# A change to a kernel

A Trainium2 kernel in raw Bass. Each change is traced through the code before it is run; then its result is given, and at the end why.

## The inputs

From the reference program:

~~~python
kernel_name = 'mk_perceiver_d2_seqx_r4_4dc64f'
~~~

The reference program's inputs, by name, type and shape:

~~~text
x: float32 [16, 64, 256]
ctx_1024: float32 [16, 1601, 256]
L0_xattn_Wq: float32 [256, 256]
L0_xattn_bq: float32 [256]
L0_xattn_Wk: float32 [256, 256]
L0_xattn_bk: float32 [256]
L0_xattn_Wv: float32 [256, 256]
L0_xattn_bv: float32 [256]
L0_attn_in_proj_w: float32 [1024, 256]
L0_attn_in_proj_b: float32 [1024]
L0_attn_conv_w: float32 [512, 1, 4]
L0_attn_conv_b: float32 [512]
L0_attn_x_proj_w: float32 [48, 512]
L0_attn_dt_proj_w: float32 [512, 16]
L0_attn_dt_proj_b: float32 [512]
L0_attn_A_log: float32 [512, 16]
L0_attn_D_param: float32 [512]
L0_attn_out_proj_w: float32 [256, 512]
L0_attn_out_proj_b: float32 [256]
L0_ffn_W_fc: float32 [1024, 256]
L0_ffn_W_proj: float32 [256, 1024]
L1_xattn_Wq: float32 [256, 256]
L1_xattn_bq: float32 [256]
L1_xattn_Wk: float32 [256, 256]
L1_xattn_bk: float32 [256]
L1_xattn_Wv: float32 [256, 256]
L1_xattn_bv: float32 [256]
L1_xattn_Wo: float32 [256, 256]
L1_xattn_bo: float32 [256]
L1_attn_Wq: float32 [256, 256]
L1_attn_bq: float32 [256]
L1_attn_Wk: float32 [256, 256]
L1_attn_bk: float32 [256]
L1_attn_Wv: float32 [256, 256]
L1_attn_bv: float32 [256]
L1_attn_Wo: float32 [256, 256]
L1_attn_bo: float32 [256]
L1_attn_Wtq: float32 [2, 256]
L1_attn_btq: float32 [2]
L1_attn_Wfq: float32 [256, 2]
L1_attn_bfq: float32 [256]
L1_ffn_gate_w: float32 [256, 8]
L1_ffn_gate_b: float32 [8]
L1_ffn_w1: float32 [8, 256, 256]
L1_ffn_b1: float32 [8, 256]
L1_ffn_w2: float32 [8, 256, 256]
L1_ffn_b2: float32 [8, 256]
~~~

## The kernel

This version passes the check below. Parts that the changes do not touch are left out, as marked.

~~~python
from contextlib import ExitStack
import numpy as np
import concourse.bass as bass
from concourse import mybir
F32 = mybir.dt.float32
F32R = mybir.dt.float32r
BF16 = mybir.dt.bfloat16
U32 = mybir.dt.uint32
ALU = mybir.AluOpType
ACT = mybir.ActivationFunctionType
AX = mybir.AxisListType
P = 128
B, L, D = 16, 64, 256
LK = 1601
TOK = B * L
TILES = TOK // P
KD = D // P
HALF = 512
EPS = 1e-5
# ... lines 20 to 26 stand in the diff
FF = 1024
FM = FF // P
H, DH = 16, 16
HG = P // DH
DV = DH + 1
E, TOPK = 8, 2
COLS = {}
_n = 0
for _name, _w in (("bq0", 2), ("bk0", 2), ("inb", 8), ("convw", 16), ("convb", 4), ("dtb", 4),
                  ("dpar", 4), ("alog", 64), ("bq5", 2), ("bk5", 2), ("b1", 16)):
    COLS[_name] = (_n, _w)
    _n += _w
NCOLS = _n
# ... lines 40 to 43 left out
def tools(nc, ctx):
    def sb(name, shape, dt=F32):
        return ctx.enter_context(nc.sbuf_tensor(name, shape, dt))
    def ps(name, shape=(P, HALF), dt=F32):
        return ctx.enter_context(nc.psum_tensor(name, list(shape), dt))
    def sem(name):
        return ctx.enter_context(nc.semaphore(name))
    return sb, ps, sem
def col(k, name, i=0):
    a, _ = COLS[name]
    return k.cols[:, a + i:a + i + 1]
def rowvec(k, name):
    return k.rows[:, ROWV[name], :]
def tile_stats(e, k, t):
    pick = (lambda a: a[:, t, :]) if isinstance(t, int) else (lambda a: a[:, bass.ds(t, 1), :].squeeze(1))
    return e.bn_stats(pick(k.stats), pick(k.x))
def load_columns(e, k, i, r, at=slice(0, LK), done=None):
    e.dma_start(k.cT[r][:, :, :, at], k.ctxT[2 * i:2 * i + 2, :, at].rearrange("b (c p) n -> p b c n", p=P)
                ).then_inc(done or k.s_dT[r], 16)
def load_rows(e, k, i, r):
# ... lines 64 to 72 stand in the diff
def project_in(e, k, n, dst, parts=range(KD)):
    c, h = n % CH, n // CH % 2
    at = (n // (2 * CH) * CH + c) * P
    for kt in parts:
        i = e.matmul(dst, k.w_in[:, kt, at:at + P], k.xT[:, kt, h * HALF:(h + 1) * HALF], start=kt == 0, stop=kt == 1)
    return i
def xb(k, n):
    if n % 4 >= 2:
        return k.xz[:, n % 2, :]
    t = 4 * (n // 4) + 2 * (n % 2)
    return k.xn[:, t:t + 2, :].rearrange("p t d -> p (t d)")
def cross_attention(nc, k, first_loads, columns, constants, loads):
    scale = 1.0 / float(D) ** 0.5
    with ExitStack() as ctx:
        sb, ps, sem = tools(nc, ctx)
# ... lines 88 to 93 left out
        qkT = sb("qkT", [P, KD, TOK])
        qbk = sb("qbk", [P, TILES])
        cT, cN, cR, s_dT, s_dN = k.cT, k.cN, k.cR, k.s_dT, k.s_dN
        prob = [sb(f"prob{r}", [P, LK]) for r in range(2)]
        pT = sb("pT", [P, ROWS + 1, P])
# ... lines 99 to 103 left out
        on = sb("on", [P, D])
        onT = sb("onT", [P, KD, P])
        S = ps("S", [P, 4 * HALF])
        tps = [ps(f"ptp{i}") for i in range(2)]
# ... lines 108 to 137 left out
        s_x0 = sem("a_x0")
        s_t0 = sem("a_t0")
        s_e0 = sem("a_e0")
        s_st = sem("a_st")
        s_ln = sem("a_ln")
        s_sd = sem("a_sd_ready")
        s_xn = sem("a_xn")
        s_tn = sem("a_tn")
        s_xT = sem("a_xT")
        s_in = sem("a_in")
        s_xb = sem("a_xb")
        block = ctx.enter_context(nc.Block())
# ... lines 150 to 158 stand in the diff
            load_rows(e, k, 0, 0)
            load_rest(e, k, 0, 0)
            e.dma_start(k.wv0[:, :, :], k.w_v0.rearrange("(c p) n -> p c n", p=P)).then_inc(k.s_wv, 16)
            for i in range(2, TILES + 1):
                if i < TILES:
                    e.wait_ge(s_sc, i - 1)
                    load_columns(e, k, i, i % 2)
                if i >= 3:
                    e.wait_ge(s_pv, i - 2)
                load_rows(e, k, i - 1, (i - 1) % 2)
                load_rest(e, k, i - 1, (i - 1) % 2)
            loads(e)
        @block.tensor
        def _(e):
# ... lines 173 to 181 left out
            def fold_query_bias():
                for m in range(KD):
                    for c in range(KD):
                        i = e.matmul(tps[1][:, m:m + 1], k.wk0T[:, c, m * P:(m + 1) * P], col(k, "bq0", c),
                                     start=c == 0, stop=c == 1)
                i.then_inc(s_fold, 1)
            def fold():
                e.wait_ge(s_fs, 1)
                for r in range(KD):
                    for c in range(KD):
                        i = e.matmul(tps[0][:, r * D:(r + 1) * D], wqT[:, c, r * P:(r + 1) * P], k.wk0T[:, c, :],
# ... lines 193 to 199 left out
            def turn_tokens(g, dst):
                for u, t in enumerate(GROUPS[g]):
                    e.wait_ge(s_x0, t + 1)
                    for c in range(KD):
                        i = e.transpose(dst[:, (2 * u + c) * P:(2 * u + c + 1) * P],
                                        prob[t // 4][:, (t % 4) * D + c * P:(t % 4) * D + (c + 1) * P], k.ident[:, :])
                i.then_inc(s_t0, 1)
            def project(g, dst):
                a, n = GROUPS[g][0] * P, len(GROUPS[g]) * P
                e.wait_ge(s_e0, g + 1)
                for m in range(KD):
                    for c in range(KD):
                        if g == 0 and m == 0 and c == 0:
                            e.wait_ge(s_fs, 3)
                        i = e.matmul(dst[m], wqk[:, c, m * P:(m + 1) * P], k.xT[:, c, a:a + n], start=c == 0, stop=c == 1)
                    i.then_inc(s_pp, 1)
            def turn(i, g):
# ... lines 217 to 223 stand in the diff
                r = i % 2
                if i == 0 and chunks[0] == 0:
                    e.wait_ge(k.s_d0, 16)
                else:
                    e.wait_ge(s_dT[r], 16 * (i // 2 + 1))
                e.wait_ge(s_ex, i)
                for c in chunks:
                    w = SC_W[c]
                    for kt in range(KD):
                        for b in range(2):
                            q = i * P + 64 * b
                            j = e.matmul(S[64 * b:64 * b + 64, c * HALF:c * HALF + w], qkT[:, kt, q:q + 64],
                                         cT[r][:, b, kt, c * HALF:c * HALF + w], start=kt == 0, stop=kt == 1)
                if 3 in chunks:
                    j.then_inc(s_sc, 1)
            def values(i, g):
                r = i % 2
                e.wait_ge(s_te, 4 * i + g + 1)
# ... lines 242 to 251 stand in the diff
            def weighted(i):
                e.wait_ge(s_on, i + 1)
                if i:
                    e.wait_ge(s_xa, i)
                for c in range(KD):
                    j = e.transpose(X[:, c * P:(c + 1) * P], on[:, c * P:(c + 1) * P], k.ident[:, :])
                j.then_inc(s_ot, 1)
            def project_out(i):
                e.wait_ge(s_oe, i + 1)
                if i == 0:
                    e.wait_ge(k.s_wv, 16)
                for c in range(KD):
                    j = e.matmul(X[:, D:2 * D], onT[:, c, :], k.wv0[:, c, :], start=c == 0, stop=c == 1)
                j.then_inc(s_wv, 1)
            def turn_normed(n):
                dst = (bank[0], bank[1], tps[0], tps[1])[n]
# ... lines 268 to 303 left out
            project(1, side(tps[1], P))
            project(2, side(tps[0], 2 * P))
            turn_tokens(3, O)
            e.wait_ge(s_qa, 3)
            turn_tokens(4, tps[1])
# ... lines 309 to 352 left out
        def _(e):
            def keep_turned():
                e.wait_ge(s_fold, 1)
                e.activation(wqT[:, :, 0:D], O[:, :].rearrange("p (c n) -> p c n", c=KD), ACT.Copy).then_inc(s_fs, 1)
            def keep_bias():
                e.wait_ge(s_fold, 2)
                e.activation(qcol, tps[1][:, 0:KD], ACT.Copy).then_inc(s_fs, 1)
            def keep_fold():
                e.wait_ge(s_fold, 3)
                e.activation(wqk[:, :, :], tps[0][:, :].rearrange("p (c n) -> p c n", c=KD), ACT.Copy).then_inc(s_fs, 1)
# ... lines 363 to 367 left out
            def softmax(i):
# ... lines 369 to 371 left out
                e.activation(prob[i % 2][:, :], S[:, 0:LK], ACT.Exp, bias=nbias[:, :], scale=scale,
                             accum_out=total[i % 2][:, :]).then_inc(s_ex, 1)
            def root(g):
                ts = slice(NORMED[g][0], NORMED[g][-1] + 1)
                e.wait_ge(s_ln, 3 * g + 2)
                e.activation(sd[:, ts], veps[:, ts], ACT.Sqrt).then_inc(s_sd, 1)
            def move_normed(n):
                e.wait_ge(s_tn, n + 1)
                src = (bank[0], bank[1], tps[0][:, :], tps[1][:, :])[n]
                e.activation(k.xT[:, :, 2 * n * P:(2 * n + 2) * P].rearrange("p c (u n) -> p c u n", u=2),
                             src.rearrange("p (u c n) -> p c u n", u=2, c=KD), ACT.Copy).then_inc(s_xT, 1)
            def root_first(f):
                ts = slice(FIRST[f][0], FIRST[f][-1] + 1)
                e.wait_ge(s_n0, 4 * f + 3)
                e.activation(sd[:, ts], veps[:, ts], ACT.Sqrt).then_inc(s_r0, 1)
            def move_first(g, src):
                a, u = GROUPS[g][0] * P, len(GROUPS[g])
                e.wait_ge(s_t0, g + 1)
                e.activation(k.xT[:, :, a:a + u * P].rearrange("p c (u n) -> p c u n", u=u),
                             src.rearrange("p (u c n) -> p c u n", u=u, c=KD), ACT.Copy).then_inc(s_e0, 1)
# ... lines 392 to 405 left out
            move(1, 0, tps[1][:, 0:P])
            move(1, 1, tps[1][:, P:2 * P])
            softmax(0)
            move_first(3, O[:, :])
            move_first(4, tps[1][:, :])
            move(3, 0, bank[0][:, 0:2 * P])
            move(3, 1, bank[0][:, 2 * P:4 * P])
            for i in range(1, TILES + 2):
                if i >= 2:
# ... lines 415 to 417 left out
                    e.activation(onT[:, :, :], X[:, 0:D].rearrange("p (c n) -> p c n", c=KD), ACT.Copy
# ... lines 419 to 437 left out
        def _(e):
            def statistics(f):
                ts = FIRST[f]
                hs = slice(ts[0], ts[-1] + 1)
# ... lines 442 to 451 left out
            def normalise_first(f):
                ts = FIRST[f]
                hs = slice(ts[0], ts[-1] + 1)
# ... lines 455 to 457 left out
                for t in ts:
                    e.tensor_scalar(prob[t // 4][:, (t % 4) * D:(t % 4 + 1) * D], k.x[:, t, :], mv[:, t, 0:1], rstd[:, t:t + 1],
# ... lines 460 to 474 left out
            def key_bias(half):
                at = slice(4 * half, 4 * half + 4)
                xs = prob[half][:, 0:4 * D].rearrange("p (t d) -> p t d", d=D)
                if half == 0:
                    e.wait_ge(s_fold, 4)
                    e.tensor_copy(qconst, X[:, D:D + 1]).then_inc(s_qr, 1)
                e.wait_ge(s_t0, (3, 5)[half])
                e.tensor_tensor(xs, xs, X[:, 0:D].unsqueeze(1).to_broadcast([P, 4, D]), ALU.mult).then_inc(s_qr, 1)
                e.wait_ge(s_qr, 2 * half + 2)
                e.reduce_sum(qraw[:, at], xs, AX.X).then_inc(s_qr, 1)
                e.wait_ge(s_qr, 2 * half + 3)
                e.tensor_scalar(qbk[:, at], qraw[:, at], qconst, scale, ALU.add, ALU.mult).then_inc(s_q0, 1)
            def evacuate(i, g):
                e.wait_ge(s_tp, 4 * i + g + 1)
# ... lines 489 to 495 stand in the diff
                e.wait_ge(s_sc, i + 1)
                e.reduce_max(mx[:, :], S[:, 0:LK], AX.X).then_inc(s_m1, 1)
                e.wait_ge(s_m1, i * 2 + 1)
                e.wait_ge(s_q0, 1 + i // 4)
                e.tensor_scalar(full_max[:, :], mx[:, :], scale, qbk[:, i:i + 1], ALU.mult, ALU.add
                                ).then_inc(s_m1, 1)
                e.wait_ge(s_m1, i * 2 + 2)
                e.wait_ge(s_ex, i)
                e.tensor_scalar(nbias[:, :], full_max[:, :], -1.0, qbk[:, i:i + 1], ALU.mult, ALU.add
                                ).then_inc(s_mx, 1)
            def deviations(g):
                ts = slice(NORMED[g][0], NORMED[g][-1] + 1)
# ... lines 508 to 513 left out
            def normalise(g):
                ts = slice(NORMED[g][0], NORMED[g][-1] + 1)
# ... lines 516 to 532 left out
            move(2, 0, tps[0][:, 0:2 * P])
            move(2, 1, tps[0][:, 2 * P:4 * P])
# ... lines 535 to 578 left out
def load_states(e, m, g):
    h = UNITS[2 * g // DS][0]
    n = 2 * g % DS
    rows = m.b_dram[h, n:n + 2, :].rearrange("n t -> (n t)")
    e.dma_start(m.bs[g % SLOTS][:, :, :].rearrange("p n t -> p (n t)"),
                rows.unsqueeze(0).to_broadcast([P, 2 * HALF])).then_inc(m.s_bs[g % SLOTS], 16)
def mamba(nc, k, m, loads):
    with ExitStack() as ctx:
        sb, ps, sem = tools(nc, ctx)
# ... lines 588 to 592 left out
        S = [k.xn[:, 4:8, :].rearrange("p t d -> p (t d)")] + [k.w_in[:, i, :] for i in range(2)]
# ... lines 594 to 596 left out
        T = ps("T", [P, 2 * HALF])
# ... lines 598 to 638 left out
        block = ctx.enter_context(nc.Block())
# ... lines 640 to 664 left out
        def _(e):
            loads(e)
            for h in range(2):
# ... lines 668 to 671 left out
                e.dma_start(m.b_dram[h], m.rows[B_AT:B_AT + DS, h * HALF:(h + 1) * HALF]).then_inc(s_bd, 16)
# ... lines 673 to 680 left out
        def _(e):
            def add_parts(c):
                e.wait_ge(s_fa, ac_at["ln", c // 2])
                e.wait_ge(s_rz, FIRST_POSITIVE.index(c) + 1)
                hs = slice(0, HALF)
                e.tensor_tensor(m.delta[:, c, hs], m.delta[:, c, hs], m.du[:, c, hs], ALU.add).then_inc(s_dup, 1)
            def steps_by_input(h, c):
# ... lines 688 to 691 left out
                hs = slice(h * HALF, (h + 1) * HALF)
# ... lines 693 to 721 left out
        def _(e):
# ... lines 723 to 746 left out
            def keep_rows(h):
                e.wait_ge(s_fp, pe_at["xj", h])
                e.activation(m.rows[:, h * HALF:(h + 1) * HALF], xq[h], ACT.Copy).then_inc(s_fa, 1)
# ... lines 750 to 819 left out
            def weigh(s, b):
# ... lines 821 to 823 left out
                for q in (2 * b, 2 * b + 1):
                    if q < 3 or not on_dve(s):
                        i = e.activation(weighed[s % 2][:, q * Q:(q + 1) * Q], T[:, q * Q:(q + 1) * Q], ACT.Copy,
# ... lines 827 to 829 left out
            e.activation(qT, Y[:, 0:HALF], ACT.Copy).then_inc(s_wt, 1)
            e.wait_ge(s_fp, pe_at["wT", 1])
            e.activation(kTb[:, :, 0:D], Y[:, HALF:2 * HALF].rearrange("p (c n) -> p c n", c=KD), ACT.Copy).then_inc(s_wt, 1)
            e.wait_ge(s_fp, pe_at["vo", 0])
            e.activation(vT, T[:, HALF:2 * HALF], ACT.Copy).then_inc(s_vo, 1)
# ... lines 835 to 838 left out
            e.activation(k.w5[0][:, :, :], qk[:, :, 0:D], ACT.Copy)
            e.activation(k.w5v[:, :, D + 2], qk[:, :, D], ACT.Copy)
            e.activation(k.bq5[:, :], Y[:, qk_at:qk_at + KD], ACT.Copy)
            e.activation(k.btq[:, 2:3], Y[:, qk_at + KD:qk_at + KD + 1], ACT.Copy).then_inc(s_qt, 1)
            e.wait_ge(s_fp, pe_at["vo", 1])
            e.activation(k.wfq[0:1, :], spare[0:1, 0:D], ACT.Copy)
            e.activation(k.w5v[:, :, 0:D], T[:, HALF:2 * HALF].rearrange("p (c n) -> p c n", c=KD), ACT.Copy).then_inc(s_vo, 1)
            def last_gates(c0):
                for c in (c0, c0 + 1):
# ... lines 848 to 864 left out
        def _(e):
# ... lines 866 to 880 left out
            def keep_rows():
                e.wait_ge(s_fp, pe_at["xj", 1])
                e.tensor_copy(m.rows[:, HALF:2 * HALF], xq[1]).then_inc(s_xe, 1)
# ... lines 884 to 888 left out
            def add_parts(c):
                e.wait_ge(s_fa, ac_at["ln", 2])
                e.wait_ge(s_rz, 2 * CH)
                hs = slice(HALF, 2 * HALF)
# ... lines 893 to 980 left out
        def _(e):
            def share_of_input(u, j, part=None):
                h, cp = UNITS[u]
                c = 2 * cp + j
                w = slice(0, HALF) if part is None else slice(part * Q, (part + 1) * Q)
# ... lines 986 to 1038 left out
            def dt_proj(h):
# ... lines 1040 to 1045 left out
                for c in range(CH):
                    at = slice(2 * DS * c, 2 * DS * c + DTR)
                    i = e.matmul(dq[c], k.w_dt[at, :], m.rows[at, h * HALF:(h + 1) * HALF], start=True, stop=True)
# ... lines 1049 to 1063 left out
            e.wait_ge(k.s_w5, k.n_w5)
# ... lines 1065 to 1072 left out
            for t in range(TILES):
                i = e.transpose(T[:, t * 2 * DS:(t + 1) * 2 * DS], m.rows[32:64, t * P:(t + 1) * P], k.ident[32:64, 32:64])
# ... lines 1075 to 1135 left out
SPAN = 32
HC = H * SPAN // P
LEAD = 3
def ffn_and_heads(nc, k):
    beta, thr, spikes = 0.9, 1.0, 5
    scale = float(DH) ** -0.5
    with ExitStack() as ctx:
        sb, ps, sem = tools(nc, ctx)
# ... lines 1144 to 1173 left out
        on = sb("hon", [P, D])
# ... lines 1175 to 1179 left out
        S = k.banks
        T = [ps(f"hT{i}") for i in range(2)]
# ... lines 1182 to 1212 left out
        block = ctx.enter_context(nc.Block())
# ... lines 1214 to 1218 left out
        first = slice(0, HT)
# ... lines 1220 to 1229 left out
        pe_steps = [("out", 2), ("t2", 0), ("t2", 1), *fc(0), ("t2", 2), ("out", 3), ("cb", 0), ("pr", 0), ("kp", 0),
                    ("cb", 1), *fc(1), ("t2", 3), ("vp", 0), ("pr", 1), *fc(2), ("t3", 0), ("kp", 1), ("pr", 2), *fc(3), ("t3", 1),
                    ("pr", 3), ("vp", 1), ("t3", 2), ("kp", 2), ("vp", 2), ("kp", 3), ("vp", 3), ("t3", 3),
                    ("qp",), ("row",), ("qk", 0), ("sum",), ("reT",), ("sumsq",), ("qk", 1), ("pf", 0), ("pf", 1)]
        ac_steps = [("r2", 1), ("x2", 0), ("x2", 1), ("r2", 2), *sq(0), ("x2", 2), ("cv", 0), ("r2", 3), ("y", 0),
                    *sq(1), ("r3", 0), ("x2", 3), ("v", 0), ("y", 1), *sq(2), ("x3", 0), ("r3", 1), ("y", 2), *sq(3), ("x3", 1),
                    ("r3", 2), ("y", 3), ("v", 1), ("x3", 2), ("v", 2), ("v", 3), ("r3", 3), ("x3", 3),
                    ("nrm",), ("qk", 0), ("reT",), ("qk", 1), ("std",)]
# ... lines 1238 to 1259 left out
        def _(e):
# ... lines 1261 to 1291 left out
            def first_layer(q):
                tok = slice(q * QT, (q + 1) * QT)
# ... lines 1294 to 1371 left out
            def scores(t, part):
# ... lines 1373 to 1380 left out
                for c in range(HC):
                    for j in (part, part + 2):
                        rows, h = slice(j * SPAN, j * SPAN + DH), j * HC + c
                        for b in range(2):
                            i = e.matmul(S[t % 2][64 * b:64 * b + 64, h * L:(h + 1) * L], qT[t % 4][rows, c, 64 * b:64 * b + 64],
                                         kT[t % 4][rows, c, 64 * b:64 * b + 64], start=part == 0 and c == 0, stop=False,
# ... lines 1387 to 1475 left out
            def phases(g):
                e.wait_ge(k.s_w5, k.n_w5)
# ... lines 1478 to 1485 left out
            def project_phase(m, g):
                e.wait_ge(s_sm, TILES - 1 + m)
                tok = slice(g * QT, (g + 1) * QT)
# ... lines 1489 to 1492 left out
            def turn_phases():
# ... lines 1494 to 1497 left out
                done(j, "reT")
            def project_turned(g):
                ac("reT")
                for u in range(2):
                    t = 2 * g + u
                    j = e.matmul((ROW, QK[0])[g][:, u * D:(u + 1) * D], k.reT[:, t * P:(t + 1) * P], k.wfq[:, :],
# ... lines 1504 to 1576 left out
        def _(e):
# ... lines 1578 to 1580 left out
            def root2(q):
                ts = slice(2 * q, 2 * q + 2)
                ve("ep2", q)
                done(e.activation(sd2[:, ts], veps2[:, ts], ACT.Sqrt), "r2", q)
            def move_turned2(q):
                pe("t2", q)
                done(e.activation(k.xT[:, :, 2 * q * P:(2 * q + 2) * P].rearrange("p c (u n) -> p c u n", u=2),
                                  normed[q][:, :].rearrange("p (u c n) -> p c u n", u=2, c=KD), ACT.Copy), "x2", q)
# ... lines 1589 to 1599 left out
            def move_y(q):
# ... lines 1601 to 1603 left out
                done(e.activation(y[q % 2][:, :], yp[q % 2], ACT.Copy), "y", q)
            def move_values(p):
# ... lines 1606 to 1608 left out
                done(e.activation(k.vx[:, 2 * p:2 * p + 2, :, 0:DH], T[0][:, :].rearrange("p (u h d) -> p u h d", u=2, d=DH),
                                  ACT.Copy), "v", p)
            def root3(q):
                ts = slice(2 * q, 2 * q + 2)
                ve("ep3", q)
                done(e.activation(sd3[:, ts], veps3[:, ts], ACT.Sqrt), "r3", q)
            def move_normed3(q):
                pe("t3", q)
                done(e.activation(k.xT[:, :, 2 * q * P:(2 * q + 2) * P].rearrange("p c (u n) -> p c u n", u=2),
                                  T[0][:, :].rearrange("p (u c n) -> p c u n", u=2, c=KD), ACT.Copy), "x3", q)
            def move_turned(t, g):
# ... lines 1620 to 1622 left out
                e.activation(pT[:, 4 * g:4 * g + 4, :], T[0][:, :].rearrange("p (u n) -> p u n", n=P), ACT.Copy
                             ).then_inc(s_te, 1)
            def move_out(t):
# ... lines 1626 to 1628 left out
                e.activation(onT[:, :, :], T[1][:, 0:D].rearrange("p (c n) -> p c n", c=KD), ACT.Copy).then_inc(s_oe, 1)
            def move_rotated(t, part):
# ... lines 1631 to 1634 left out
                e.activation(dst[:, :, :], T[1][:, :].rearrange("p (c n) -> p c n", n=P), ACT.Copy
# ... lines 1636 to 1639 left out
            def root(h):
                hs = slice(HT * h, HT * (h + 1))
                e.wait_ge(s_ln, 3 * h + 2)
                e.activation(sd[:, hs], veps[:, hs], ACT.Sqrt).then_inc(s_sd, 1)
            def move_normed(n):
                e.wait_ge(s_tx, n + 1)
                e.activation(k.xT[:, :, 2 * n * P:(2 * n + 2) * P].rearrange("p c (u n) -> p c u n", u=2),
                             (O if n == 3 else T[1])[:, :].rearrange("p (u c n) -> p c u n", u=2, c=KD), ACT.Copy
# ... lines 1648 to 1679 left out
            done(e.activation(bvT[:, :, :], X[:, 0:D].rearrange("p (c n) -> p c n", c=KD), ACT.Copy), "cv", 0)
# ... lines 1681 to 1699 left out
            move_rotated(1, 1)
            move_normed3(2)
            step(0)
            move_values(2)
            move_values(3)
            step(1)
            step(2)
            move_normed3(3)
            for i in range(3, TILES + 1):
                step(i)
            ve("nrm2")
            done(e.activation(k.nrm[:, 1, first], k.nrm[:, 0, first], ACT.Sqrt), "nrm")
# ... lines 1712 to 1718 stand in the diff
            done(e.activation(std, var, ACT.Sqrt), "std")
            move_normed(2)
# ... lines 1721 to 1726 stand in the diff
            for r in range(2):
                e.memset(rot[r][:, :, DH:SPAN], 0.0).then_inc(s_z, 1)
            e.wait_ge(s_fp, pe_at["out", 3])
            for r in range(2):
                e.memset(v2[r][:, :, :, :, :], 0.0).then_inc(s_z, 1)
            hd = DH // 2
            sn = [k.trig[:, 1, i * hd:(i + 1) * hd].unsqueeze(1).to_broadcast([P, 2 * H, hd]) for i in range(2)]
            e.wait_ge(k.s_w4, k.n_w4)
            cs = k.trig[:, 0, :].unsqueeze(1).to_broadcast([P, 2 * H, DH])
            def turn_pairs(t):
                e.wait_ge(s_b, t + 1)
                e.wait_ge(s_fv, ve_at["k", t // 2])
# ... lines 1739 to 1745 left out
            def spread_values(t):
# ... lines 1747 to 1750 left out
                for u in range(2):
                    rows = slice(64 * u, 64 * u + 64)
                    for b in range(2):
                        src = (k.vx if b == u else k.vs)[rows, t, :, :].rearrange("p (h w) d -> p h w d", w=2)
                        j = e.tensor_copy(v2[t % 2][rows, :, b, u, :], src[:, :, u, :])
# ... lines 1756 to 1763 left out
        def _(e):
# ... lines 1765 to 1769 left out
            def done(ins, *name):
                mark(ins, ve_at, "ve", s_fv, *name)
# ... lines 1772 to 1780 left out
            def deviations2(q):
                ts = slice(2 * q, 2 * q + 2)
# ... lines 1783 to 1788 left out
            def normalise2(q):
                ts = slice(2 * q, 2 * q + 2)
# ... lines 1791 to 1828 left out
            def deviations3(q):
                ts = slice(2 * q, 2 * q + 2)
# ... lines 1831 to 1836 left out
            def normalise3(q):
                ts = slice(2 * q, 2 * q + 2)
# ... lines 1839 to 1848 left out
            def keys(p):
                pe("kp", p)
                done(e.tensor_tensor(k.qkb[:, 2 * p:2 * p + 2, H:2 * H, :], O[:, :].rearrange("p (u h d) -> p u h d", u=2, d=DH),
                                     rowvec(k, "bk4").rearrange("p (h d) -> p h d", d=DH).unsqueeze(1).to_broadcast(
                                         [P, 2, H, DH]), ALU.add), "k", p)
# ... lines 1854 to 1893 left out
            def deviations(h):
                hs = slice(HT * h, HT * (h + 1))
# ... lines 1896 to 1901 left out
            def normalise(h):
                hs = slice(HT * h, HT * (h + 1))
# ... lines 1904 to 1990 left out
            keys(0)
# ... lines 1992 to 2017 left out
            keys(1)
# ... lines 2019 to 2021 left out
            keys(2)
            spike(3, 1)
            spike(3, 2)
            keys(3)
# ... lines 2026 to 2053 left out
def phase_and_experts(nc, k, out):
    scale = 1.0 / float(D) ** 0.5
    n_pairs = float(L * L)
    with ExitStack() as ctx:
        sb, ps, sem = tools(nc, ctx)
# ... lines 2059 to 2077 left out
        reT = k.reT
# ... lines 2079 to 2089 left out
        BK = [ps(f"BK{i}") for i in range(8)]
        HB, OB = BK[0:2], BK[2:4]
# ... lines 2092 to 2094 left out
        RE = 4
# ... lines 2096 to 2129 left out
        block = ctx.enter_context(nc.Block())
        pe_steps = [("scores", 0), ("v", 0, 0), ("pT", 0), ("v", 0, 1), ("pv", 0, 0), ("pv", 0, 1), ("qk", 0), ("qp",),
                    ("qk", 1), ("row",), ("v", 1, 0), ("sum",), ("v", 1, 1), ("sumsq",), ("scores", 1), ("reT",),
                    ("pT", 1), ("pf", 0), ("pf", 1), ("pv", 1, 0), ("pv", 1, 1)]
        ac_steps = [("exp0", 0), ("exp", 0), ("v", 0, 0), ("pT", 0), ("v", 0, 1), ("qk", 0), ("qk", 1), ("nrm",),
                    ("v", 1, 0), ("v", 1, 1), ("std",), ("reT",), ("exp0", 1), ("exp", 1), ("pT", 1)]
# ... lines 2136 to 2149 left out
        half = lambda h: slice(HT * h, HT * (h + 1))
# ... lines 2151 to 2167 left out
        def _(e):
# ... lines 2169 to 2171 left out
            def phases(g):
                ve("masked", 0)
                for t in (HT + 2 * g, HT + 2 * g + 1):
                    for c in range(KD):
                        i = e.matmul(BK[SUMS][:, 3 * t:3 * t + 3], k.xT[:, c, t * P:(t + 1) * P], k.w5v[:, c, D:D + 3],
# ... lines 2177 to 2179 left out
            def project(m):
                for c in range(KD):
                    i = e.matmul(BK[QK[m]][:, :], k.w5[0][:, c, m * P:(m + 1) * P], k.xT[:, c, HALF:TOK], start=c == 0, stop=c == 1)
                done(i, "qk", m)
            def spread_rows():
                ve("diag")
                done(e.matmul(BK[ROW][:, :], k.same_batch[:, :], diag.rearrange("p g t n -> p (g t n)"), start=True, stop=True),
                     "row")
            def batch_sum():
                ve("rowsum")
                done(e.matmul(BK[SUMS][:, 64:64 + HT], k.same_batch[:, :], rowsum[:, half(1)], start=True, stop=True), "sum")
            def batch_squares():
                ve("rowsq")
                done(e.matmul(BK[SUMS][:, 128:128 + HT], k.same_batch[:, :], rowsq[:, half(1)], start=True, stop=True), "sumsq")
            def scores(h):
                if h:
                    ac("v", 1, 1)
                for u, t in enumerate(tiles_of(h)):
                    for c in range(KD):
                        for b in range(2):
                            q = slice(t * P + 64 * b, t * P + 64 * b + 64)
                            i = e.matmul(BK[SC[h]][64 * b:64 * b + 64, u * L:(u + 1) * L], qT[:, c, q],
# ... lines 2202 to 2204 left out
            def turn_phases():
                ve("re")
                ac("v", 1, 0)
                for u, t in enumerate(tiles_of(1)):
                    i = e.transpose(BK[RE][0:5, u * P:(u + 1) * P], re[:, t, :], k.ident[:, :])
                done(i, "reT")
            def values(h, g, parts=(0, 1)):
                if h:
                    ac("qk", g)
                for u in parts:
                    t = HT * h + 2 * g + u
                    for c in range(KD):
                        i = e.matmul(BK[VB[h][g]][:, u * D:(u + 1) * D], k.xT[:, c, t * P:(t + 1) * P], k.w5v[:, c, 0:D],
# ... lines 2218 to 2220 left out
            def project_phase(g):
                ac("reT")
                if g:
                    ve("var")
                for u in range(2):
                    t = HT + 2 * g + u
                    i = e.matmul(BK[PF[g]][:, u * D:(u + 1) * D], reT[:, t * P:(t + 1) * P], k.wfq[:, :], start=True, stop=True)
                done(i, "pf", g)
            def turn(h):
# ... lines 2230 to 2232 left out
                for u, t in enumerate(tiles_of(h)):
                    i = e.transpose(BK[PT[h]][:, u * P:(u + 1) * P], pb[:, t, :], k.ident[:, :])
                done(i, "pT", h)
            def weigh(h, g):
# ... lines 2237 to 2240 left out
                for u in range(2):
                    t = HT * h + 2 * g + u
                    i = e.matmul(BK[PV[h][g]][:, u * D:(u + 1) * D], pT[:, t, :], v[:, t, :], start=True, stop=True)
                done(i, "pv", h, g)
            def turn_normed(h, g):
                e.wait_ge(s_xn, HT * h + 2 * g + 2)
                for u in range(2):
                    for c in range(KD):
                        i = e.transpose(BK[XN[h][g]][:, (2 * u + c) * P:(2 * u + c + 1) * P],
                                        k.xn[:, HT * h + 2 * g + u, c * P:(c + 1) * P], k.ident[:, :])
                i.then_inc(s_tp, 1)
            def scores_of_experts(h, g):
# ... lines 2253 to 2256 left out
                for u in (2 * g, 2 * g + 1):
                    t = HT * h + u
                    for c in range(KD):
                        i = e.matmul(BK[GATE[h]][:, u * E:(u + 1) * E], k.xT[:, c, t * P:(t + 1) * P], k.wg[:, c, :],
# ... lines 2261 to 2272 left out
            def hidden(n, blocks=range(KD)):
# ... lines 2274 to 2278 left out
                tok = slice(h * HALF, (h + 1) * HALF)
                for m in blocks:
                    if n:
                        e.wait_ge(s_r, 2 * (n - 1) + m + 1)
                    cols = slice(m * P, (m + 1) * P)
# ... lines 2284 to 2291 left out
            def turn_shares(h):
# ... lines 2293 to 2297 left out
                for u, t in enumerate(tiles_of(h)):
                    i = e.transpose(BK[CB[h]][0:E, u * P:(u + 1) * P], comb[:, t, :], k.ident[:, :])
                i.then_inc(s_cp, 1)
            def first_shares(h, g):
# ... lines 2302 to 2306 left out
                for u in range(2):
                    i = e.matmul(BK[SH[h][g]][:, u * D:(u + 1) * D], combT[h][:, (2 * g + u) * P:(2 * g + u + 1) * P],
                                 k.b2[:, :], start=True, stop=True)
                i.then_inc((s_o, s_s1)[h], 1)
            def output(n, pairs=range(2)):
# ... lines 2312 to 2315 left out
                for g in pairs:
                    e.wait_ge(s_a, 2 * n + g + 1)
                    for u in range(2):
                        tok = slice((2 * g + u) * P, (2 * g + u + 1) * P)
# ... lines 2320 to 2386 left out
        def _(e):
# ... lines 2388 to 2390 left out
            def large(j):
                e.wait_ge(k.s_w[j % SLOTS_W], 16 * (j // SLOTS_W + 1))
                e.activation(k.w_hi[j // 2][:, j % 2, :, :], k.raw[j % SLOTS_W][:, :, :], ACT.Copy).then_inc(s_hi, 1)
            def move(m):
                pe("qk", m)
                done(e.activation(qT[:, m, HALF:TOK], BK[QK[m]][:, :], ACT.Identity, bias=k.bq5[:, m:m + 1]), "qk", m)
            def move_values(h, g):
                pe("v", h, g)
                t = HT * h + 2 * g
                done(e.activation(flat(v[:, t:t + 2, :]), BK[VB[h][g]][:, :], ACT.Copy), "v", h, g)
            def norms():
                ve("nrm2")
                done(e.activation(nrm[:, 1, half(1)], nrm[:, 0, half(1)], ACT.Sqrt), "nrm")
            def spread():
                ve("var")
# ... lines 2406 to 2412 stand in the diff
                for b in range(2):
                    rows = slice(64 * b, 64 * b + 64)
                    done(e.activation(pb[rows, half(h), 64 * b:64 * b + 64], sm[rows, half(h), :], ACT.Exp, scale=scale),
                         ("exp0", "exp")[b], h)
            def move_probabilities(h):
                pe("pT", h)
                done(e.activation(pT[:, half(h), :], BK[PT[h]][:, :].rearrange("p (t n) -> p t n", n=P), ACT.Copy), "pT", h)
            def move_normed(h):
                for part in ("hi", "all"):
                    for g in range(2):
                        e.wait_ge(s_tp, 2 * h + g + 1)
                        t = HT * h + 2 * g
                        dst = (k.x_hi if part == "hi" else k.xT)[:, :, t * P:(t + 2) * P]
                        e.activation(dst.rearrange("p c (u n) -> p c u n", u=2),
                                     BK[XN[h][g]][:, :].rearrange("p (u c n) -> p c u n", u=2, c=KD), ACT.Copy).then_inc(s_xh, 1)
# ... lines 2428 to 2441 left out
            def shares_across(h):
                e.wait_ge(s_cp, h + 1)
                e.activation(combT[h], BK[CB[h]][0:E, :], ACT.Copy).then_inc(s_ct, 1)
# ... lines 2445 to 2479 left out
            rectify(5)
            large(12)
            large(13)
            root(1)
            rectify(6)
            large(14)
            move_normed(1)
            large(15)
            rectify(7)
            rectify(8)
            shares_across(1)
            for n in range(9, 2 * E):
# ... lines 2492 to 2497 stand in the diff
                e.wait_ge(s_hi, j + 1)
                e.tensor_tensor(k.w_lo[j // 2][:, j % 2, :, :], k.raw[j % SLOTS_W][:, :, :],
                                k.w_hi[j // 2][:, j % 2, :, :].bitcast(F32), ALU.subtract).then_inc(s_lp, 1)
        @block.vector
        def _(e):
            pe = lambda *name: e.wait_ge(s_pe, pe_at[name])
            ac = lambda *name: e.wait_ge(s_ac, ac_at[name])
            def done(ins, *name):
                mark(ins, ve_at, "ve", s_ve, *name)
            def chain(ins, *name):
                done(ins, *name)
                e.wait_ge(s_ve, ve_at[name])
# ... lines 2510 to 2514 left out
            def phases():
                hs = half(1)
                pe("qp")
                chain(e.tensor_tensor(qp[:, hs, :], BK[SUMS][:, 3 * HT:6 * HT].rearrange("p (t g) -> p t g", g=3),
# ... lines 2519 to 2525 left out
            def distances():
                hs = half(1)
                pe("row")
                for g in range(2):
                    i = e.tensor_tensor(dd[:, g], wide(qp[:, hs, g]),
                                        BK[ROW][:, g * HT * L:(g + 1) * HT * L].rearrange("p (t n) -> p t n", n=L), ALU.subtract)
# ... lines 2532 to 2535 left out
            def spreads():
# ... lines 2537 to 2543 left out
                chain(e.tensor_scalar(mean[:, hs], BK[SUMS][:, 64:64 + HT], 1.0 / n_pairs, None, ALU.mult), "mean")
# ... lines 2545 to 2547 left out
            def masks():
# ... lines 2549 to 2554 left out
                done(e.tensor_scalar(var[:, hs], BK[SUMS][:, 128:128 + HT], 1.0 / (n_pairs - 1.0), None, ALU.mult), "var")
# ... lines 2556 to 2568 left out
            def shift(h):
                hs = half(h)
                pe("scores", h)
                for u, t in enumerate(tiles_of(h)):
                    i = e.scalar_tensor_tensor(sm[:, t, :], BK[SC[h]][:, u * L:(u + 1) * L], qp[:, t, 2:3], ok[h][:, u, :],
# ... lines 2574 to 2580 left out
            def denominators(h):
                ac("exp", h)
                ts = half(h)
                for b in range(2):
                    rows = slice(64 * b, 64 * b + 64)
                    i = e.reduce_sum(tot[rows, ts], pb[rows, ts, 64 * b:64 * b + 64], AX.X)
                chain(i, "den", h)
                done(e.reciprocal(ri[:, ts], tot[:, ts]), "ri", h)
            def add_phases(g):
# ... lines 2590 to 2592 left out
                done(e.tensor_tensor(x, x, BK[PF[g]][:, :], ALU.add), "pf", g)
            def residuals(h, g):
# ... lines 2595 to 2598 left out
                for u in range(2):
                    t = HT * h + 2 * g + u
                    i = e.scalar_tensor_tensor(k.x[:, t, :], BK[PV[h][g]][:, u * D:(u + 1) * D], ri[:, t:t + 1], k.x[:, t, :],
# ... lines 2602 to 2620 left out
            def rest_of_normed(h):
                for g in range(2):
                    tok = slice((HT * h + 2 * g) * P, (HT * h + 2 * g + 2) * P)
# ... lines 2624 to 2626 left out
            def choose(h):
# ... lines 2628 to 2633 left out
                then(e.tensor_tensor(score[:, hs, :], BK[GATE[h]][:, 0:HT * E].rearrange("p (t x) -> p t x", x=E),
# ... lines 2635 to 2658 left out
            def add_shares(h):
                for g in range(2):
# ... lines 2661 to 2666 left out
                    e.tensor_tensor(x, x, BK[SH[h][g]][:, :], ALU.add).then_inc((s_a, s_b1)[h], 1)
# ... lines 2668 to 2728 left out
def perceiver(nc, t, out):
    with ExitStack() as ctx:
        sb, ps, sem = tools(nc, ctx)
        k = Names()
        k.ctx, k.ctxT = t["ctx"], t["ctxT"]
        k.x = sb("x", [P, TILES, D])
        k.xn = sb("xn", [P, TILES, D])
        k.xT = sb("xT", [P, KD, TOK])
        k.ident = sb("ident", [P, P])
        k.cols = sb("cols", [P, NCOLS])
        k.rows = sb("rows", [P, NROWS, D])
        k.b_dram = nc.dram_tensor("b_rows", (2, DS, HALF), F32, kind="Internal").ap()
        k.trig = sb("trig", [P, 2, DH])
        k.causal = sb("causal", [P, L])
        k.masked16 = sb("masked16", [P, L], BF16)
        k.ident16 = sb("ident16", [P, P], BF16)
        k.same_batch = sb("same_batch", [P, P])
# ... lines 2746 to 2758 stand in the diff
        k.n_w4 = 16 * (5 + KD)
        k.s_w2 = sem("s_w2")
        k.n_w2 = 16 * 7 + 1
        k.s_ws = sem("s_ws")
        k.s_wi = sem("s_wi")
        k.s_out = sem("s_out")
        k.s_bv = sem("s_bv")
        k.s_rows, k.s_const, k.s_w0, k.s_wv = (sem(n) for n in ("s_rows", "s_const", "s_w0", "s_wv"))
        k.s_x = [sem(f"s_x{i}") for i in range(len(FIRST))]
        k.s_d0 = sem("s_d0")
        k.n_ident = k.n_const = 5 + 3 + 3 + E
        k.n_w0 = 48
# ... lines 2771 to 2775 left out
        ctx1 = ctx.enter_context(ExitStack())
        sb1, _, _ = tools(nc, ctx1)
        k.wq0, k.wk0T, k.wv0 = (sb1(n, [P, KD, D]) for n in ("wq0", "wk0T", "wv0"))
        k.cT = [sb1(f"cT{r}", [P, 2, KD, LK]) for r in range(2)]
        k.cN = [sb1(f"cN{r}", [P, 2, ROWS, D]) for r in range(2)]
        k.cR = [sb1(f"cR{r}", [REST, 2, D]) for r in range(2)]
        k.s_dR = [sem(f"a_dR{r}") for r in range(2)]
# ... lines 2783 to 2785 left out
        def load_vectors(e, a, b, s):
            e.dma_start(k.rows[:, a:b, :].rearrange("p r d -> p (r d)"),
                        t["rows"][a:b].rearrange("r d -> (r d)").unsqueeze(0).to_broadcast([P, (b - a) * D])
                        ).then_inc(s, 16)
        def early_loads(e):
            e.dma_start(k.w_in[:, :, :], t["w_in"].rearrange("(c p) n -> p c n", p=P)).then_inc(k.s_wi, 16)
            e.dma_start(k.w_xp[:, :, 0:DTR + DS], t["w_xp"][:, 0:DTR + DS].rearrange("(c p) n -> p c n", p=P)
                        ).then_inc(k.s_w2, 16)
            e.dma_start(k.w_xp[:, :, C_AT:C_AT + DS], t["w_xp"][:, DTR + DS:DTR + 2 * DS].rearrange("(c p) n -> p c n", p=P)
                        ).then_inc(k.s_w2, 16)
            for c in range(CH):
                e.dma_start(k.w_dt[2 * DS * c:2 * DS * c + DTR, :], t["w_dt"][:, c * P:(c + 1) * P]).then_inc(k.s_w2, 16)
# ... lines 2798 to 2803 stand in the diff
            e.dma_start(k.wg[:, :, :], t["wg"].rearrange("(c p) n -> p c n", p=P)).then_inc(k.s_w6, 16)
            e.dma_start(k.gateb[:, :], t["gateb"].unsqueeze(0).to_broadcast([P, E])).then_inc(k.s_w6, 16)
            e.dma_start(k.b2[:, :], t["b2"]).then_inc(k.s_w6, 16)
        def first_loads(e):
            tiles = t["x"].rearrange("b l d -> (b l) d").rearrange("(t p) d -> p t d", p=P)
            def load_tokens(f):
                ts = slice(FIRST[f][0], FIRST[f][-1] + 1)
                e.dma_start(k.x[:, ts, :], tiles[:, ts, :]).then_inc(k.s_x[f], 16)
            load_tokens(0)
            for n, w in (("wq0", k.wq0), ("wk0T", k.wk0T)):
                e.dma_start(w[:, :, :], t[n].rearrange("(c p) n -> p c n", p=P)).then_inc(k.s_w0, 16)
            load_columns(e, k, 0, 0, slice(0, 2 * HALF), k.s_d0)
            load_tokens(1)
            load_columns(e, k, 0, 0, slice(2 * HALF, LK))
# ... lines 2818 to 2822 left out
        def constants(e):
# ... lines 2824 to 2832 left out
            chain(e.memset(k.ident[:, :], 0.0))
            keep(k.ident[:, :], ALU.not_equal, 1.0, 0, [[-1, P]], 1)
            for a in (80, 112):
                i = e.memset(k.w_xp[:, :, a:a + DS], 0.0)
            i.then_inc(k.s_w2, 1)
            chain(e.memset(k.causal[:, :], 1.0))
            for b in range(2):
                keep(k.causal[64 * b:64 * b + 64, :], ALU.is_ge, 0.0, 0, [[-1, L]], 1)
            chain(e.memset(k.diag64[:, :], 0.0))
            for b in range(2):
                keep(k.diag64[64 * b:64 * b + 64, :], ALU.not_equal, 1.0, 0, [[-1, L]], 1)
            chain(e.memset(k.same_batch[:, :], 0.0))
            for b in range(2):
# ... lines 2846 to 2851 stand in the diff
        sb4, sb3 = (tools(nc, c)[0] for c in (ctx4, ctx3))
        k.w5v = sb4("w5v", [P, KD, D + 3])
        k.w5 = [k.w5v[:, :, 0:D] if i == 2 else sb4(f"w5{i}", [P, KD, D]) for i in range(4)]
        k.qp = sb4("qp", [P, TILES, 3])
        k.qsq = sb4("qsq", [P, TILES, 2])
        k.bq5 = sb4("bq5", [P, KD])
        k.re = sb4("re", [P, TILES, 5])
# ... lines 2859 to 2865 stand in the diff
        k.w4 = [sb3(f"w4{i}", [P, KD, D]) for i in range(4)]
        k.c0T = sb3("c0T", [P, KD, TOK])
        k.w_fc = sb3("w_fc", [P, KD, FF])
        k.w_pr = sb3("w_pr", [P, FM, D])
        def late_weights(e):
            e.dma_start(k.w_fc[:, :, :], t["w_fc"].rearrange("(c p) n -> p c n", p=P)).then_inc(k.s_w3, 16)
            e.dma_start(k.w_pr[:, :, :], t["w_pr"].rearrange("(c p) n -> p c n", p=P)).then_inc(k.s_w3, 16)
            for i in range(4):
                e.dma_start(k.w4[i][:, :, :], t[f"w4{i}"].rearrange("(c p) n -> p c n", p=P)).then_inc(k.s_w4, 16)
            e.dma_start(k.w5v[:, :, D:D + 2], t["wtq"].rearrange("(c p) n -> p c n", p=P)).then_inc(k.s_w5, 16)
            for i in range(4):
                e.dma_start(k.w5[i][:, :, :], t[f"w5{i}"].rearrange("(c p) n -> p c n", p=P)).then_inc(k.s_w5, 16)
            for c in range(KD):
# ... lines 2879 to 2883 left out
        pctx = ctx.enter_context(ExitStack())
        _, ps, _ = tools(nc, pctx)
        k.banks = [ps(f"hS{i}", [P, 2 * HALF]) for i in range(2)]
        with ExitStack() as mctx:
# ... lines 2888 to 2890 left out
            m.rows = k.xn[:, 0:4, :].rearrange("p t d -> p (t d)")
            m.u, m.sres, m.delta, m.du = (sb(n, [P, CH, TOK]) for n in ("u", "sres", "delta", "du"))
# ... lines 2893 to 2906 left out
        with ExitStack() as ectx:
# ... lines 2908 to 2912 left out
            k.x_hi, k.x_lo = (sb(n, [P, KD, TOK], F32R) for n in ("x_hi", "x_lo"))
# ... lines 2914 to 2922 left out
def layout(inputs):
    a = {n: np.asarray(v) for n, v in inputs.items()}
    T = np.transpose
# ... lines 2926 to 2933 left out
    rows = [a[n] for n in ("L0_xattn_bv", "L0_attn_out_proj_b", "L1_xattn_bq", "L1_xattn_bk", "L1_xattn_bv",
                           "L1_xattn_bo", "L1_attn_bv", "L1_attn_bo", "L1_attn_bfq")]
    return {
        "x": a["x"], "ctx": a["ctx_1024"], "ctxT": T(a["ctx_1024"], (0, 2, 1)),
        "cols": np.concatenate(cols, axis=1), "rows": np.stack(rows),
# ... lines 2939 to 2943 left out
        "wtq": T(a["L1_attn_Wtq"]), "wfq": T(a["L1_attn_Wfq"]), "btq": a["L1_attn_btq"],
# ... lines 2945 to 2961 left out
~~~

## The check

Each version is built for the chip and then run in the instruction-level simulator with its race detector on. The run must end, and the outputs must be finite and agree with the reference within bounds. A version can fail by a data race, a semaphore race, a deadlock, NaN or inf, wrong values, a read of memory that it has not written, or a refusal by the build. The simulator fills memory that was never written with NaN and refuses most reads of bytes that still belong to an earlier tile.

## Change 1, to the kernel above

~~~diff
--- before.py
+++ after.py
@@ -20,7 +20,8 @@
 NEG = -3.0e38
 ROWS = LK // P
 MAIN = ROWS * P
-REST = LK - MAIN
+REST = 88
+CUT = LK - REST
 SC_W = [min(HALF, LK - c * HALF) for c in range(4)]
 DI, DS, DTR, KC = 512, 16, 16, 4
 CH = DI // P
@@ -64,9 +65,7 @@
     e.dma_start(k.cN[r][:, :, :, :], k.ctx[2 * i:2 * i + 2, 0:MAIN, :].rearrange("b (p c) d -> p b c d", c=ROWS)
                 ).then_inc(k.s_dN[r], 16)
 def load_rest(e, k, i, r):
-    for rows in (slice(0, 64), slice(64, REST)):
-        e.dma_start(k.cR[r][rows, :, :], k.ctx[2 * i:2 * i + 2, MAIN + rows.start:MAIN + rows.stop, :].rearrange("b p d -> p b d")
-                    ).then_inc(k.s_dR[r], 16)
+    e.dma_start(k.cR[r][:, :, :], k.ctx[2 * i:2 * i + 2, CUT:LK, :].rearrange("b p d -> p b d")).then_inc(k.s_dR[r], 16)
 NORMED = (range(0, 4), range(4, 7), range(7, 8))
 FIRST = (range(0, 1), range(1, 4), range(4, TILES))
 GROUPS = (range(0, 1), range(1, 2), range(2, 4), range(4, 6), range(6, TILES))
@@ -150,9 +149,11 @@
         bank = [S[:, i * HALF:(i + 1) * HALF] for i in range(4)]
         groups = [range(0, 4), range(4, 8), range(8, 12), range(12, 13)]
         def keys(c):
-            return slice(c, c + (P - 1) * ROWS + 1, ROWS) if c < ROWS else slice(MAIN, LK)
+            return slice(c, c + (P - 2) * ROWS + 1, ROWS) if c < ROWS else slice(CUT, LK)
+        def n_turned(c):
+            return P - 1 if c < ROWS else REST
         def n_keys(c):
-            return P if c < ROWS else REST
+            return len(range(c, CUT, ROWS)) if c < ROWS else REST
         @block.sync
         def _(e):
             first_loads(e)
@@ -217,7 +218,7 @@
                 if 4 * i + g >= 2:
                     e.wait_ge(s_te, 4 * i + g - 1)
                 for c in groups[g]:
-                    j = e.transpose(tps[g % 2][0:n_keys(c), (c % 4) * P:(c % 4 + 1) * P], prob[i % 2][:, keys(c)],
+                    j = e.transpose(tps[g % 2][0:n_turned(c), (c % 4) * P:(c % 4 + 1) * P], prob[i % 2][:, keys(c)],
                                     k.ident[:, :])
                 j.then_inc(s_tp, 1)
             def scores(i, chunks=range(4)):
@@ -242,10 +243,10 @@
                 if g == 0:
                     e.wait_ge(s_on, i)
                 if g == 3:
-                    e.wait_ge(k.s_dR[r], 32 * (i // 2 + 1))
+                    e.wait_ge(k.s_dR[r], 16 * (i // 2 + 1))
                 for c in groups[g]:
                     for b in range(2):
-                        v = cN[r][:, b, c, :] if c < ROWS else cR[r][:, b, :]
+                        v = cN[r][0:n_keys(c), b, c, :] if c < ROWS else cR[r][:, b, :]
                         j = e.matmul(O[64 * b:64 * b + 64, 0:D], pT[0:n_keys(c), c, 64 * b:64 * b + 64], v,
                                      start=c == 0, stop=c == ROWS)
                 return j
@@ -489,7 +490,7 @@
                 if g == 0:
                     e.wait_ge(s_pv, i)
                 n, c0 = len(groups[g]), groups[g][0]
-                rows = n_keys(c0)
+                rows = n_turned(c0)
                 e.tensor_copy(pT[0:rows, c0:c0 + n, :],
                               tps[g % 2][0:rows, 0:n * P].rearrange("p (c n) -> p c n", n=P)).then_inc(s_te, 1)
             def maximum(i):
@@ -1712,7 +1713,7 @@
             move_phase(0)
             step(TILES + 1)
             pe("reT")
-            done(e.activation(k.reT[:, 0:HALF], T[0][0:5, :], ACT.Copy), "reT")
+            done(e.activation(k.reT[0:5, 0:HALF], T[0][0:5, :], ACT.Copy), "reT")
             root(1)
             move_phase(1)
             ve("var")
@@ -1721,6 +1722,7 @@
             move_normed(3)
         @block.gpsimd
         def _(e):
+            e.memset(k.reT[:, 0:HALF], 0.0)
             e.memset(k.vx[:, :, :, DH:DV], 1.0).then_inc(s_z, 1)
             for c, a in ((0, 1.0), (3, 1.0), (4, 0.1)):
                 e.memset(k.re[:, :, c], a)
@@ -2406,7 +2408,7 @@
                 done(e.activation(std[:, half(1)], var[:, half(1)], ACT.Sqrt), "std")
             def move_phases():
                 pe("reT")
-                done(e.activation(reT[:, HALF:TOK], BK[RE][0:5, :], ACT.Copy), "reT")
+                done(e.activation(reT[0:5, HALF:TOK], BK[RE][0:5, :], ACT.Copy), "reT")
             def exponentials(h):
                 ve("sub", h)
                 e.wait_ge(s_z, h + 1)
@@ -2492,6 +2494,7 @@
                 rectify(n)
         @block.gpsimd
         def _(e):
+            e.memset(reT[:, HALF:TOK], 0.0)
             for h in range(2):
                 e.memset(pb[:, HT * h:HT * (h + 1), :], 0.0).then_inc(s_z, 1)
             for j in range(ON_DVE, 2 * E):
@@ -2746,13 +2749,14 @@
         k.diag64 = sb("diag64", [P, L])
         k.iota8 = sb("iota8", [P, E])
         k.stats = sb("stats", [P, TILES, 6])
-        k.wfq = sb("wfq", [5, D])
+        k.wfq = sb("wfq", [P, D])
         k.btq = sb("btq", [P, 3])
         k.wg = sb("wg", [P, KD, E])
         k.gateb = sb("gateb", [P, E])
         k.b2 = sb("b2", [E, D])
         k.s_w5, k.s_w6 = sem("s_w5"), sem("s_w6")
         k.n_w5 = 16 * 8
+        k.s_wz = sem("s_wz")
         k.n_w6 = 16 * 3
         k.s_w3, k.s_w4 = sem("s_w3"), sem("s_w4")
         k.n_w3 = 32
@@ -2798,6 +2802,7 @@
             e.dma_start(k.w_out[:, :, :], t["w_out"].rearrange("(c p) n -> p c n", p=P)).then_inc(k.s_w2, 16)
             load_vectors(e, 1, NROWS, k.s_rows)
             e.dma_start(k.trig[:, :, :], t["trig"]).then_inc(k.s_w4, 16)
+            e.wait_ge(k.s_wz, 1)
             e.dma_start(k.wfq[1:3, :], t["wfq"]).then_inc(k.s_w5, 16)
             e.dma_start(k.wfq[3:5, :], t["rows"][ROWV["bo5"]:ROWV["bfq"] + 1]).then_inc(k.s_w5, 16)
             e.dma_start(k.btq[:, 0:2], t["btq"].unsqueeze(0).to_broadcast([P, 2])).then_inc(k.s_w5, 16)
@@ -2846,6 +2851,7 @@
                 chain(e.memset(k.same_batch[64 * b:64 * b + 64, 64 * b:64 * b + 64], 1.0))
             for i in range(E):
                 chain(e.memset(k.iota8[:, i:i + 1], float(i)))
+            e.memset(k.wfq[:, :], 0.0).then_inc(k.s_wz, 1)
         cross_attention(nc, k, first_loads, columns, constants, early_loads)
         ctx1.close()
         ctx4, ctx3 = (ctx.enter_context(ExitStack()) for _ in range(2))
@@ -2859,7 +2865,7 @@
         k.nrm = sb4("nrm", [P, 2, TILES])
         k.small = sb4("small", [P, 8, TILES])
         k.shares = k.w_out[:, :, :].rearrange("p (m a) n -> p m (a n)", a=2)
-        k.reT = k.rows[0:5, 0:4, :].rearrange("p r d -> p (r d)")
+        k.reT = k.rows[:, 0:4, :].rearrange("p r d -> p (r d)")
         k.dist = k.rows[:, 4:6, :].rearrange("p r d -> p (r d)").rearrange("p (t n) -> p t n", n=L)
         k.dev, k.sm = (k.xz[:, i, :].rearrange("p (t n) -> p t n", n=L) for i in range(2))
         k.ok = k.w_xp[:, :, 0:L]
~~~

### Trace

1. The hunks in order.
   - `REST` goes from 65 to 88, and `CUT = LK - REST = 1513` is new.
   - `load_rest` becomes one DMA into `cR[r]`, adding 16 to `s_dR[r]`.
   - `keys`, `n_turned` and `n_keys` set the slices of `prob`, `tps`, `pT` and `cN`.
   - `turn` writes `n_turned` rows of `tps`.
   - `values` waits for 16 per load instead of 32 and cuts `cN` to `n_keys` rows.
   - `evacuate` copies `n_turned` rows.
   - Both ACT writes of `reT` name rows 0:5.
   - Two GpSimd memsets clear `reT`, one half in each block.
   - `wfq` grows to `[P, D]`, with semaphore `s_wz`, a wait in `early_loads` and a memset in `constants`.
   - `k.reT` now views all partitions of `k.rows[:, 0:4, :]`.

2. Are all keys covered once? `ROWS = 1601 // 128 = 12` and `MAIN = 1536`. For c=0, `range(0, 1513, 12)` ends at 1512, giving 127 keys. For c=1 the candidate 1513 is excluded, giving 126, and c=11 ends at 11+12*125=1511, also 126. The sum is 127+11*126 = 1513, and the rest is 1513..1600, 88 keys. The total is 1601, with no key counted twice.

3. Do value rows match probability rows? `load_rows` puts key 12p+c at `cN[p, b, c]`. `keys(c)` starts at c with step 12, so transposed row p is key 12p+c. For c=5, row 125 is key 1505 on both sides. For c=12, row p is key 1513+p, and `ctx[..., CUT:LK]` puts that key at `cR[p]`. They match.

4. Are the slices in bounds? `slice(c, c+126*12+1, 12)` has 127 elements, and for c=11 its last index is 1523, below 1601. The transpose output is 127 by 128, matching `tps[...][0:127]`. For c=12 it is 88 rows. `evacuate` takes 127 rows for groups 0 to 2 and 88 for group 3, exactly what `turn` wrote. `values` reads 127, 126 or 88 rows, never more than were copied. Row 126 of c≥1 is copied and unused, so key 1513 is not doubled.

5. Is the matmul legal with K = 127, 126 and 88? Both operands start at partition 0 with equal counts: `pT[0:n_keys(c), ...]` against `cN[0:n_keys(c), ...]`, or 88 rows of `cR`. The output stays 64 rows by 256 columns in O, and `start=c == 0` still opens the group. K does not alter the output quadrants that the Trainium skill's PSUM page ties the written-bits to. This closes.

6. Does `s_dR` count correctly? Tile 0 waits for 16 on r=0, tile 2 for 32, tile 6 for 64; tile 7 waits for 64 on r=1. Each load adds 16. Can the loads of tiles 0 and 2 mix? Tile 2 loads at loop i=3 after `s_pv >= 1`, and tile 0's values waited on its full 16 before that. The last load, tile 7 at i=8, follows `s_pv >= 6`, so tile 5 has released slot 1. Two loads in flight never share a slot semaphore, which satisfies the Trainium skill's DMA page on completion counts.

7. Does memory grow? `cR` has the same 2*D words per partition. A tensor of five rows already reserves its bytes on every partition, so `wfq` costs nothing new.

8. Who writes `wfq` before its first K=128 read? The memset clears rows 0..127 and adds 1 to `s_wz`. `early_loads` runs as `loads(e)` on the sync queue, waits for 1, then loads rows 1:3 and 3:5. ACT writes row 0 in the mamba block. Rows 5..127 remain zero. Could the wait hang? The memset is the last constant, and nothing printed in `constants` depends on the late sync loads. The two DMAs still add to `s_w5`, which the phase code waits on as `k.n_w5`; the number of increments is unchanged at 16*8.

9. Who writes `reT` rows 5..127? In `ffn_and_heads` the memset clears columns 0:512, ACT writes rows 0:5, and `project_turned` reads t=0..3, which is those columns. In the experts block the memset clears 512:1024 and `project_phase` reads t=4..7. Every product from row 5 on is 0*0, with no NaN.

10. Can a memset follow the ACT write? In the experts block, the `pb` memsets after it increment `s_z`. ACT passes `exponentials(0)` with `s_z >= 1` before `("reT",)` in `ac_steps`. In the ffn block, the later Pool memsets of `k.re` feed `re`, whose transpose precedes ACT's `pe("reT")`; their exact wait is left out. Each Pool core runs its shares of the instructions in order, and an instruction completes only when all eight cores are done, so the ordering carries once those later memsets are waited on.

11. Does a memset destroy live row vectors? `reT[:, 0:HALF]` covers rows 0 and 1 of `k.rows`, and `HALF:TOK` covers rows 2 and 3. Before, only partitions 0..4 were overwritten, and late. By the order in `layout`, row 0 is `L0_xattn_bv`, row 1 `L0_attn_out_proj_b`, and 2 and 3 the L1 query and key biases. Rows 2 and 3 serve `keys(p)` in the ffn block and are dead in the experts block, so that half closes.

12. Row 1 is harder. The ffn memset has no wait of its own, and `("out", 2)` and `("out", 3)` still run in that block. If their residuals read the row 1 bias there, the memset races with the read. If the bias is added to x inside mamba, a wait on `s_rows` there also orders the load before the memset. The residual lines and the `ROWV` names are left out. No printed line in the ffn block reads row 0 or 1, so this remains an open risk and not a fault shown.

13. Weighing. The key split, slot counts and zero padding all close arithmetically. The riskiest new access is `e.memset(k.reT[:, 0:HALF], 0.0)` over rows 0 and 1; an unseen early read of the out-projection bias would make it a data race. The printed later uses, `rowvec(k, "bk4")` among them, lie outside those rows. A pass is the likelier forecast, with a data race as the main alternative.

Verdict before the run: it passes the check (chance of passing: 60 in 100).

### Result

The version passed the check. It also gave the right result on a Trainium2 chip.

## Why change 1 passed

A near version failed with a data race:

~~~text
RaceCondition: Single-core race (core 0)
WRITE(wfq) without proper synchronization with prior op WRITE(wfq) which is Pool instruction #27, but this WRITE is only synchronized with Pool instructions through #26. The current op is SDMA packets on HWDGE queue of SP (qSPDynamicHW) engines 0,1 (#42 on engine 0).
Prior Instruction I-899 :  PL Memset wait:S[s_const]>=19 out=[dt.float32@wfq_set:[[256, 128], [1, 256]]] mode=Const constant=0  update:S[s_w5]++1
[cut]
~~~

From that version to this one:

~~~diff
--- before.py
+++ after.py
@@ -2756,5 +2756,6 @@
         k.b2 = sb("b2", [E, D])
         k.s_w5, k.s_w6 = sem("s_w5"), sem("s_w6")
-        k.n_w5 = 16 * 8 + 1
+        k.n_w5 = 16 * 8
+        k.s_wz = sem("s_wz")
         k.n_w6 = 16 * 3
         k.s_w3, k.s_w4 = sem("s_w3"), sem("s_w4")
@@ -2802,4 +2803,5 @@
             load_vectors(e, 1, NROWS, k.s_rows)
             e.dma_start(k.trig[:, :, :], t["trig"]).then_inc(k.s_w4, 16)
+            e.wait_ge(k.s_wz, 1)
             e.dma_start(k.wfq[1:3, :], t["wfq"]).then_inc(k.s_w5, 16)
             e.dma_start(k.wfq[3:5, :], t["rows"][ROWV["bo5"]:ROWV["bfq"] + 1]).then_inc(k.s_w5, 16)
@@ -2850,5 +2852,5 @@
             for i in range(E):
                 chain(e.memset(k.iota8[:, i:i + 1], float(i)))
-            e.memset(k.wfq[:, :], 0.0).then_inc(k.s_w5, 1)
+            e.memset(k.wfq[:, :], 0.0).then_inc(k.s_wz, 1)
         cross_attention(nc, k, first_loads, columns, constants, early_loads)
         ctx1.close()
~~~

The easiest place to break is `wfq`. The change zeroes the whole tensor with `e.memset(k.wfq[:, :], 0.0)` on the Pool queue, while the SP queue loads rows 1:3 and 3:5 of the same tensor. Both write rows 1 to 4, so the zeroes must land first.

`e.wait_ge(k.s_wz, 1)` stands directly before the two DMAs, and the memset carries `.then_inc(k.s_wz, 1)`. In the near version the memset added 1 to `s_w5`, with `k.n_w5 = 16 * 8 + 1`. That count protected only the later readers, since SP did not wait for the memset. The message names the pair: the Pool memset I-899, Pool instruction #27, against an SP-queue DMA write of `wfq`, ordered only through #26. That it is the first of the two `wfq` DMAs is likely. The memset is last in `constants`, so an order through #26 misses exactly it.

The deciding rule, from the code and the message, is that two writers of the same bytes on different queues, with no barrier between them, need a wait before the second writer. A completion count that only the reader waits on leaves them unordered. The eight DMAs on `s_w5` still make `16 * 8`, and `s_wz` has a single increment in the printed lines. The key split also holds: 127 + 11*126 + 88 = 1601. The version gave the right result on the chip.

The trace in hindsight. The forecast was right. Step 8 decided it: it paired the memset and its `s_wz` increment with the wait before the `wfq` loads. The trace made another place the riskiest, the `reT` memset over rows 0 and 1 of `k.rows`. The pass shows no race there in the simulator, and the chip result was right.

Step 11 is false in "Rows 2 and 3 serve `keys(p)`": `keys(p)` reads one row, `rowvec(k, "bk4")`. Steps 10, 11 and 12 rested partly on left-out lines: the wait of `re` in the ffn block, the `ROWV` names and the residual reads. The recounted numbers in steps 2, 3, 4 and 6 hold.

To carry over. When a memset is added to clear a tensor that DMAs on another queue then fill in part, check that the DMA queue waits for the memset before it issues. An increment added to the count that the final reader waits on does not order the two writers.
